# A change to a kernel

A Trainium2 kernel in raw Bass. Each change is traced through the code before it is run; then its result is given, and at the end why.

## The inputs

From the reference program:

~~~python
kernel_name = 'mk_flamingo_gated_d2_seqx_r4_f7f0a2'
~~~

The reference program's inputs, by name, type and shape:

~~~text
x: float32 [8, 256, 256]
ctx_1024: float32 [8, 120, 256]
mask_Bx1x1xS2_ff0: float32 [8, 1, 1, 120]
g_xattn: float32 [2]
g_ffn: float32 [2]
L0_xattn_Wq: float32 [256, 256]
L0_xattn_bq: float32 [256]
L0_xattn_Wk: float32 [256, 256]
L0_xattn_bk: float32 [256]
L0_xattn_Wv: float32 [256, 256]
L0_xattn_bv: float32 [256]
L0_xattn_Wo: float32 [256, 256]
L0_xattn_bo: float32 [256]
L0_ffn_router_w: float32 [256, 8]
L0_ffn_w_gate: float32 [8, 256, 688]
L0_ffn_w_up: float32 [8, 256, 688]
L0_ffn_w_down: float32 [8, 688, 256]
L1_xattn_Wq: float32 [256, 256]
L1_xattn_bq: float32 [256]
L1_xattn_Wk: float32 [256, 256]
L1_xattn_bk: float32 [256]
L1_xattn_Wv: float32 [256, 256]
L1_xattn_bv: float32 [256]
L1_xattn_Wo: float32 [256, 256]
L1_xattn_bo: float32 [256]
L1_ffn_router_w: float32 [8, 256]
L1_ffn_w1_all: float32 [8, 256, 256]
L1_ffn_w2_all: float32 [8, 256, 256]
~~~

## The kernel

This version passes the check below. Parts that the changes do not touch are left out, as marked.

~~~python
from contextlib import ExitStack
import concourse.bass as bass
from concourse import mybir
F32 = mybir.dt.float32
BF16 = mybir.dt.bfloat16
I32 = mybir.dt.int32
U32 = mybir.dt.uint32
ALU = mybir.AluOpType
ACT = mybir.ActivationFunctionType
X = mybir.AxisListType.X
P = 128
NEG = -1000000000.0
def need(eng, sem, value):
    if not isinstance(value, int) or value > 0:
        eng.wait_ge(sem, value)
def apart(eng, passed, *waits):
    for sem, v in waits:
        need(eng, sem, v)
    if any(not isinstance(v, int) for _, v in waits):
        eng.sem_inc(passed, 1)
def flamingo_kernel(nc, x, ctx_rows, mask, g_xattn, g_ffn, attn_w, attn_b, router_w, experts, out):
    NB, S, D = x.shape
    K = ctx_rows.shape[1]
    H = 16
    DH = D // H
    HP = P // DH
    KT = D // P
    NT = NB * S // P
    QT = S // P
# ... lines 30 to 32 left out
    TOPK = 2
    HID = [experts[0][0].shape[2], experts[1][0].shape[2]]
    KD = [-(-h // P) for h in HID]
    ROWS = NT * P * TOPK
    EARLY = 5
    N1 = -(-(EARLY * NT * P // NB * TOPK - NE * (P - 1)) // P)
    HALF = P // 2
    most = {x: min(NE, (ROWS // P - x) * P // (HALF + 1)) for x in range(ROWS // P - NE + 1, ROWS // P + 1)}
    FULL = min(f for f in range(ROWS // P) if all(2 * max(x - f, 0) + n <= NE for x, n in most.items()))
    BLOCKS = FULL + NE
# ... lines 43 to 46 left out
    DX = D + 2
    UPW = [2 * HID[0], HID[1]]
    EW = [KT * UPW[l] + KD[l] * D for l in range(2)]
    U3 = 3
    RING = 12
    NSEM = 6
    UX = (U3, RING)
    assert BLOCKS % RING == 0 and RING % NSEM == 0 and U3 < NSEM
    assert QT == 2 and KT == 2 and N1 < BLOCKS
    xs_dram = nc.dram_tensor("xs_dram", [NE * REGION + P, DX], F32, kind="Internal").ap()
    ys_dram = nc.dram_tensor("ys_dram", [ROWS + BLOCKS * P, D], F32, kind="Internal").ap()
    es = ExitStack()
    with es:
        def sb(name, shape, dt=F32):
            return es.enter_context(nc.sbuf_tensor(name, shape, dt))
        def sem(name):
            return es.enter_context(nc.semaphore(name))
        x_sb = sb("x_sb", [P, NT, D])
        w_all = sb("w_all", [P, NE * EW[0]])
        w_att = sb("w_att", [P, 4, KT, D])
# ... lines 67 to 71 left out
        bv = sb("bv", [P, D])
        bo = sb("bo", [P, D])
        bo_rows = sb("bo_rows", [P, D], BF16)
        gates = sb("gates", [P, 4])
        tg = sb("tg", [P, 4])
        mask3 = sb("mask3", [P, NB, K], BF16)
        mask_col = sb("mask_col", [P, NB])
        kv_at = (NE - 1) * EW[0]
        kT_all = w_all[:, kv_at:kv_at + NB * KT * K].rearrange("p (b m k) -> p b m k", b=NB, m=KT)
        v_early = sb("v_early", [P, 2, HP, 3, DH])
        v_late = w_all[:, kv_at + NB * KT * K:kv_at + NB * KT * K + (NB - 2) * HP * 3 * DH].rearrange(
# ... lines 83 to 85 left out
        ctx_sb = q_flat[:, 0:NB * D].rearrange("p (b d) -> p b d", b=NB)
        ctxT = w_all[:, (NE - 2) * EW[0]:(NE - 2) * EW[0] + KT * NB * K].rearrange("p (k b n) -> p k b n", k=KT, b=NB)
# ... lines 88 to 92 left out
        xn2 = sb("xn2", [P, 6, DX])
        share = sb("share", [P, 3968])
        probs = share[:, 0:2048].rearrange("p (h g j q) -> p h g j q", h=2, g=2, j=4)
        ctx_n = share[:, 3072:3328]
        mT = share[:, 3328:3392].bitcast(BF16)
        xn2T = share[:, 3456:3712].rearrange("p (k n) -> p k n", k=KT)
        xn1 = share[:, 2048:2560].rearrange("p (t d) -> p t d", t=QT)
        xn1T = share[:, 2560:3072].rearrange("p (k s) -> p k s", k=KT)
        act_sb = share[:, 0:688]
        h_sb = share[:, 688:1376]
# ... lines 103 to 108 stand in the diff
        ring_at = NE * EW[1] + NB * QT * TOPK * D
        y_ring = w_all[:, ring_at:ring_at + RING * D].rearrange("p (u d) -> p u d", u=RING)
        xg_ring = w_all[:, (NE - 3) * EW[0]:(NE - 3) * EW[0] + RING * DX].rearrange("p (u d) -> p u d", u=RING)
        assert ring_at + RING * D <= (NE - 3) * EW[0]
        xn2T_last = q_flat[:, 1280:1280 + KT * P].rearrange("p (k n) -> p k n", k=KT)
        zrow = q_flat[:, 2 * KT * 2 * S - DX:2 * KT * 2 * S]
        yg = w_all[:, NE * EW[1]:NE * EW[1] + NB * QT * TOPK * D].rearrange("p (b t k d) -> p b t k d", b=NB, t=QT, k=TOPK)
        mask_at = (NE - 3) * EW[0]
        mask_f = w_all[:, mask_at:mask_at + NB * K].rearrange("p (b k) -> p b k", b=NB)
        mask_hi = w_all[:, mask_at + NB * K:mask_at + NB * K + NB * K // 2].bitcast(BF16).rearrange("p (b k) -> p b k", b=NB)
        ctx_q = sb("ctx_q", [P, 2 * (2 * P + DH)])
        recT = sb("recT", [P, 2, 8])
        st1 = sb("st1", [P, 2, QT, 6])
        mv1 = sb("mv1", [P, 2, QT, 2])
        ve1 = sb("ve1", [P, 2, QT])
        rstd1 = sb("rstd1", [P, 2, QT])
        nm1 = sb("nm1", [P, 2, QT])
        st2 = sb("st2", [P, QT, 6])
        mv2 = sb("mv2", [P, QT, 2])
        ve2 = sb("ve2", [P, QT])
        rstd2 = sb("rstd2", [P, QT])
        nm2 = sb("nm2", [P, QT])
        full_e = share[:, 2048:2048 + NE * NT].rearrange("p (e t) -> p e t", e=NE)
        full_c = share[:, 2176:2176 + NE * NE].rearrange("p (e f) -> p e f", e=NE)
        full_j = share[:, 2240:2240 + N1 * NE].rearrange("p (j e) -> p j e", e=NE)
        full_n, full_at, full_u = (share[:, 2400 + n * NE:2400 + (n + 1) * NE] for n in range(3))
        full_x, full_t = (share[:, 2432 + n * N1:2432 + (n + 1) * N1] for n in range(2))
# ... lines 136 to 148 left out
        be = sb("be", [P, BLOCKS])
        tokid = sb("tokid", [P, NT])
        spare = sb("spare", [P, BLOCKS])
# ... lines 152 to 157 left out
        prod = sb("prod", [P, 2, TOPK, NE])
        idxf = sb("idxf", [P, 2, TOPK])
        top8 = sb("top8", [P, NT, 8])
        onehot = sb("onehot", [P, 2, TOPK, NE])
        maskb = sb("maskb", [P, 2, NE], BF16)
        cumb = sb("cumb", [P, NE], BF16)
        slotf = sb("slotf", [P, 2, TOPK])
        slot_now = sb("slot_now", [P, 2, 2, TOPK], I32)
        cnt = sb("cnt", [P, NE])
        pad_i = sb("pad_i", [P, NE], I32)
        xrow_i = sb("xrow_i", [P, BLOCKS], I32)
        woff_i = sb("woff_i", [P, BLOCKS], I32)
        srow_i = sb("srow_i", [P, NE], I32)
        zsum = sb("zsum", [P, NT])
        wcomb = sb("wcomb", [P, NT, TOPK])
# ... lines 173 to 178 left out
        sel_rows = sb("sel_rows", [P, 4, K], BF16)
# ... lines 180 to 191 left out
        mhalf = sb("mhalf", [P, QT])
        ps = es.enter_context(nc.psum_tensor("ps", [P, 8, 512], F32))
# ... lines 194 to 202 left out
        L_ctx = [sem(f"ctx_loaded{h}") for h in range(2)]
        L_exp = sem("experts_loaded")
        L_last = sem("last_expert_loaded")
        L_xg = [sem(f"block_loaded{u}") for u in range(NSEM)]
        D_y = [sem(f"block_stored{u}") for u in range(NSEM)]
        D_sc = [[sem(f"tile{t}_scattered{b}") for t in range(2)] for b in range(NB)]
        D_pad = sem("pads_scattered")
        D_gl = [sem(f"results_loaded{b}") for b in range(NB)]
        D_out = [sem(f"out_stored{i}") for i in range(2)]
        C_id = sem("identity_ready")
        C_g = sem("consts_pool")
        C_sum = sem("part_rows_step")
        C_sel = sem("part_selectors_ready")
        C_mf = sem("mask_rows_zeroed")
        C_v = sem("consts_vector")
        C_a = sem("gates_ready")
# ... lines 219 to 223 left out
        p_k, p_xnT, p_q, p_v, p_ctx = (sem(n) for n in ("k_psum", "xn1T_psum", "q_psum", "v_psum", "ctxT_psum"))
# ... lines 225 to 230 left out
        a_k, a_xnT, a_q, a_ctx = (sem(n) for n in ("k_sb_ready", "xn1T_ready", "q_ready", "ctxT_ready"))
# ... lines 232 to 238 left out
        d_v = sem("values_ready")
# ... lines 240 to 257 left out
        b_x, b_up, b_h, b_hT, b_y = (sem(n) for n in ("blkT_psum", "up_psum", "h_used", "hT_psum", "y_psum"))
        e_x, e_act, e_hT, e_hTv, e_y, e_h = (sem(n) for n in ("blkT_ready", "act_ready", "hT_ready_a", "hT_ready_v", "y_ready", "h_ready"))
# ... lines 260 to 262 left out
        d_e0 = sem("first_experts_ready")
        d_xid = sem("block_tokens_read")
        g_dest = sem("block_rows_ready")
        block = es.enter_context(nc.Block())
        BANK_C = ((0, 1), (5, 7))
# ... lines 268 to 274 stand in the diff
            if G % NU == NU - 1:
                return ps[:, 5, KT * P:2 * KT * P] if G < NU else ps[:, 2, 0:KT * P]
            return ps[:, 6, 0:KT * P]
        LAST_LOGITS = ((7, 6, 3), (5, 5, 5))
        def rank_psum(B, n):
# ... lines 280 to 284 left out
        def run_blocks(l, step):
            for j in range(BLOCKS):
                step(j, j % U3, j == 0, j == BLOCKS - 1)
        J0 = (0, BLOCKS)
        def loads(l, j):
            n = [sum(1 if i < FULL else 2 for i in range(j % NSEM, z, NSEM)) for z in (BLOCKS, j + 1)]
            return n[0] * l + n[1]
        def stored(l, j):
            return D_y[j % NSEM], 16 * (BLOCKS // NSEM * l + j // NSEM + 1)
# ... lines 294 to 300 left out
        REST = HID[0] - (KD[0] - 1) * P
        LAST_K = HALF + REST
        DOWN = [[(c, c * P, P if c < KD[0] - 1 else LAST_K) for c in range(KD[0])],
                [(c, c * P, P) for c in range(KD[1])]]
        assert KD == [6, 2] and REST <= HALF and HID[1] == KD[1] * P
        WS0 = (4, BLOCKS)
        def by_weights(l, j):
            return WS0[l] <= j < FULL
# ... lines 309 to 314 stand in the diff
        stage_end = q_flat[:, 1008:1008 + KT * 3 * P].rearrange("p (k n) -> p k n", k=KT)
        assert 1008 + KT * 3 * P <= 2 * KT * 2 * S - DX
        def set_bank(j, n):
            return 3 * ((j - WS0[0]) % 2) + n
        def load_expert(eng, l, e, pace):
            loaded = L_last if l == 0 and e == NE - 1 else L_exp
            slot = w_all[:, bass.ds(e * EW[l], EW[l])]
            ups, down = experts[l][:-1], experts[l][-1]
# ... lines 323 to 327 left out
            dst = slot[:, KT * UPW[l]:EW[l]].rearrange("p (c n) -> p c n", c=KD[l])
            pace(2 if l == 0 else 1)
            if l == 0:
                eng.dma_start(dst[:, 0:KD[0] - 1, :], down[bass.ds(e, 1), 0:HID[0] - REST, :].rearrange(
                    "e (c p) n -> p (e c) n", p=P)).then_inc(loaded, 16)
                pace(3)
                eng.dma_start(dst[0:LAST_K, KD[0] - 1, :],
                              down[bass.ds(e, 1), HID[0] - LAST_K:HID[0], :].rearrange("e p n -> p (e n)")).then_inc(loaded, 16)
            else:
                eng.dma_start(dst, down[bass.ds(e, 1), :, :].rearrange("e (c p) n -> p (e c) n", p=P)).then_inc(loaded, 16)
# ... lines 338 to 343 left out
        def _(sp):
            xv = x.rearrange("b (t p) d -> p (b t) d", p=P)
            def load_att(l, i, s):
                sp.dma_start(w_att[:, i, :, :], attn_w[l][i].rearrange("(k p) n -> p k n", p=P)).then_inc(s, 16)
            def load_wo(l):
                for m in range(2):
                    sp.dma_start(w_att[64 * m:64 * m + 64, 3, :, :],
                                 attn_w[l][3][P * m:P * m + P, :].rearrange("(h r) n -> r h n", h=2)).then_inc(L_wo, 16)
            def load_ctx(h):
                sp.dma_start(ctx_sb[0:K, 4 * h:4 * h + 4, :],
# ... lines 354 to 360 left out
            sp.dma_start(bv[:, :], v_b.unsqueeze(0).to_broadcast([P, D])).then_inc(L_vr, 16)
# ... lines 362 to 364 left out
            sp.dma_start(bo[:, :], o_b.unsqueeze(0).to_broadcast([P, D])).then_inc(L_gates, 16)
# ... lines 366 to 372 left out
            for l in range(2):
                for e in range(NE - 1 if l == 0 else NE):
                    if l == 0 and e == NE - 2:
                        sp.wait_ge(p_k, 4)
                        sp.wait_ge(p_v, NB)
# ... lines 378 to 383 left out
                def load_block(j):
# ... lines 385 to 391 left out
                    n = P if j < FULL else HALF
                    sp.dma_start(block_x(l, j)[0:n, :], xs_dram[bass.ds(row, n), :]).then_inc(L_xg[j % NSEM], 16)
                    if j >= FULL:
                        row = sp.value_load(srow_i[0:1, j - FULL:j - FULL + 1], min_val=0, max_val=NE * REGION)
                        sp.dma_start(block_x(l, j)[HALF:P, :], xs_dram[bass.ds(row, HALF), :]).then_inc(L_xg[j % NSEM], 16)
# ... lines 397 to 422 left out
                if l == 0:
                    sp.dma_start(xs_dram[NE * REGION:NE * REGION + P, :], zrow).then_inc(D_pad, 16)
                    sp.dma_start(bv[:, :], v_b.unsqueeze(0).to_broadcast([P, D])).then_inc(L_b1, 16)
                    sp.dma_start(bo[:, :], o_b.unsqueeze(0).to_broadcast([P, D])).then_inc(L_b1, 16)
# ... lines 427 to 434 left out
                for j in range(FULL, BLOCKS):
# ... lines 436 to 439 left out
                        load_att(1, 1, L_wk)
                        load_att(1, 0, L_wq)
                        load_att(1, 2, L_wv)
                        load_wo(1)
# ... lines 444 to 450 stand in the diff
            ov = out.rearrange("b (t p) d -> p b t d", p=P)
            for b in range(NB):
                sp.wait_ge(d_comb, 2 * BY_V + 2 * (b + 1))
                sp.dma_start(ov[:, b, :, :], x_sb[:, 2 * b:2 * b + 2, :]).then_inc(D_out[b % 2], 16)
# ... lines 455 to 457 left out
        def _(g):
# ... lines 459 to 466 left out
            g.affine_select(out=hmask[:], in_=hmask[:], compare_op=ALU.is_ge, fill=0.0, base=0,
                            pattern=[[-DH, HP]], channel_multiplier=1).then_inc(C_g, 1)
# ... lines 469 to 471 left out
            g.affine_select(out=hmask[:], in_=hmask[:], compare_op=ALU.is_ge, fill=0.0, base=DH - 1,
                            pattern=[[DH, HP]], channel_multiplier=-1).then_inc(C_g, 1)
# ... lines 474 to 484 left out
            def late_consts():
# ... lines 486 to 495 left out
                ramp(thr_half[:], NT, HALF, HALF, 0).then_inc(C_g, 1)
                ramp(jrow[:], N1, 1, 0, 0).then_inc(C_g, 1)
                ramp(jrow_x[:], N1, P, -REGION, 0).then_inc(C_g, 1)
                ramp(tokid[:], NT, TOPK * P, 0, TOPK).then_inc(C_g, 1)
                ramp(spare[:], BLOCKS, P, ROWS, 1).then_inc(C_g, 1)
# ... lines 501 to 505 left out
            def part_consts():
# ... lines 507 to 514 left out
                g.tensor_copy(sel_rows[:, :, :], sel_sum[:, :].unsqueeze(2).to_broadcast([P, 4, K])).then_inc(C_sel, 1)
# ... lines 516 to 538 left out
            def token_numbers(B):
# ... lines 540 to 542 left out
                g.tensor_copy(xn2[:, s:s + 2, D], tokid[:, 2 * b:2 * b + 2]).then_inc(g_id, 1)
# ... lines 544 to 551 left out
            def store_block(l, j):
# ... lines 553 to 559 left out
                g.wait_ge(e_y, J + 1)
                g.indirect_dma_start(ys_dram, bass.IndirectOffsetOnAxis(ap=dest_i[:, w:w + 1], axis=0),
                                     block_y(l, j), None).then_inc(stored(l, j)[0], 16)
            for l in range(2):
# ... lines 564 to 600 left out
                def up_done(j, n):
                    g.wait_ge(b_up, 4 * j + n if l == 0 else 4 * BLOCKS + j + 1)
# ... lines 603 to 611 left out
                g.memset(zrow[:, D:D + 1], 1000000.0).then_inc(g_z, 1)
# ... lines 613 to 641 left out
        def _(a):
# ... lines 643 to 648 left out
            for g in range(4):
                a.dma_start(mask_f[Q4 * g:Q4 * g + 3, :, :], mask.unsqueeze(0).to_broadcast([3, NB, K])).then_inc(L_mask, 16)
            a.dma_start(mask_col[0:K, :], mask.rearrange("b k -> k b"), allow_slow_non_contiguous=True).then_inc(L_mcol, 16)
            a.wait_ge(C_id, 2)
            a.activation(first_act[:, :], ident[:, 0:1], ACT.Identity, scale=ident[:, 0:1])
            for l in range(2):
                def ctx_evac(h):
                    for k in range(KT):
                        a.wait_ge(p_ctx, 4 * l + 2 * h + k + 1)
                        a.copy(ctxT[:, k, 4 * h:4 * h + 4, :].rearrange("p b n -> p (b n)"),
                               ps[:, BANK_C[h][k], 0:4 * K]).then_inc(a_ctx, 1)
                def k_evac(h, m):
                    a.wait_ge(p_k, 4 * l + 2 * h + m + 1)
                    a.activation(kT_all[:, 4 * h:4 * h + 4, m, :], ps[:, BANK_K[l][h][m], 0:4 * K].rearrange("p (b n) -> p b n", b=4),
                                 ACT.Identity, bias=bk[:, l, m:m + 1]).then_inc(a_k, 1)
# ... lines 664 to 671 left out
                def xnT_evac(B, bank):
                    a.wait_ge(p_xnT, B + 1)
                    need(a, p_q, 2 * B)
                    a.copy(xn1T[:, :, :], ps[:, bank, :].rearrange("p (k n) -> p k n", k=KT)).then_inc(a_xnT, 1)
# ... lines 676 to 684 left out
                def max_evac(G):
                    a.wait_ge(p_m, G + 1)
                    need(a, p_e, G)
                    a.copy(mT, ps[:, 0, 0:P]).then_inc(a_m, 1)
                def exp(G, h):
# ... lines 690 to 694 left out
                    if l == 0:
                        a.activation(dst, src, ACT.Exp, bias=mask_col[0:K, b:b + 1]).then_inc(a_e[h], 1)
# ... lines 697 to 711 left out
                def weigh(b, k):
                    a.wait_ge(D_gl[b], 16)
# ... lines 714 to 778 left out
                def stage_weights(j, part, off):
                    src = w_all[:, bass.ds(off - EW[0], KT * UPW[0])].rearrange("p (k g n) -> p k g n", k=KT, g=2)
                    first = j == WS0[0]
                    if part == 0:
                        a.wait_ge(*((p_o, NU) if first else (b_up, 4 * (j - 1) + 1)))
                        a.copy(stage_gate[:, :, :], src[:, :, 0, 0:4 * P]).then_inc(a_stage, 1)
                    if part == 1:
                        a.wait_ge(*((p_o, NU) if first else (b_up, 4 * (j - 1) + 2)))
                        a.copy(stage_up[:, :, :], src[:, :, 1, 0:4 * P]).then_inc(a_stage, 1)
                    if part == 2:
                        a.wait_ge(*((p_lg, NU) if first else (b_up, 4 * (j - 1) + 4)))
                        for k in range(KT):
                            end = stage_end[:, k, :]
                            a.copy(end.rearrange("p (g n) -> p g n", g=3)[:, 0:3:2, :], src[:, k, :, 4 * P:5 * P])
                            i = a.copy(end[:, P:2 * P].rearrange("p (g n) -> p g n", g=2)[:, :, 0:REST], src[:, k, :, 5 * P:5 * P + REST])
# ... lines 794 to 798 left out
                def gates_by_weights(j):
                    more = j + 1 < FULL
                    if more:
                        off = stage_offset(j + 1)
# ... lines 803 to 805 left out
                    if more:
                        stage_weights(j + 1, 0, off)
                        stage_weights(j + 1, 1, off)
# ... lines 809 to 813 left out
                    a.activation(act_w[HALF:LAST_K, 5 * P:6 * P], ps[0:REST, set_bank(j, 2), P:2 * P],
                                 ACT.Silu).then_inc(e_act, 1)
                    if more:
                        stage_weights(j + 1, 2, off)
                def gates_by_tokens(j):
                    for q in range(2):
                        a.wait_ge(b_up, 4 * j + 2 * q + 1)
                        need(a, e_h, 2 * j - 1 + q)
                        a.activation(act_sb[:, 344 * q:344 * q + 344], ps[:, 2 * q, 0:344], ACT.Silu).then_inc(e_act, 1)
# ... lines 823 to 830 stand in the diff
                    else:
                        gates_by_tokens(j)
                    if j + 1 == WS0[0]:
                        off = stage_offset(j + 1)
                        for part in range(3):
                            stage_weights(j + 1, part, off)
                    if first:
# ... lines 838 to 840 left out
                    if last:
                        top_exp()
                def hT_evac(j):
                    a.wait_ge(b_hT, 2 * OLD0 + by_tokens(1, j) + 1)
                    need(a, b_y, BLOCKS + j - 1)
                    a.copy(hT[:, KD[1] * (j % 2):KD[1] * (j % 2) + KD[1], :],
                           ps[:, 4, 0:HID[1]].rearrange("p (c n) -> p c n", c=KD[1])).then_inc(e_hT, 1)
                def y_evac(j):
                    a.wait_ge(b_y, BLOCKS + j + 1)
                    if j >= RING:
                        a.wait_ge(*stored(1, j - RING))
                    a.copy(block_y(1, j), ps[:, 6, 0:D]).then_inc(e_y, 1)
                def blk1(j, u, first, last):
                    a.wait_ge(b_up, 4 * BLOCKS + j + 1)
                    a.wait_ge(e_h, 2 * BLOCKS + j - 1)
# ... lines 856 to 858 left out
                    if j >= 2:
                        y_evac(j - 2)
# ... lines 861 to 870 left out
                    if last:
                        hT_evac(j)
                        y_evac(j - 1)
                        y_evac(j)
                run_blocks(l, (blk0, blk1)[l])
        @block.vector
        def _(v):
# ... lines 878 to 891 left out
            def split_mask(piece):
                a, z = ((0, 2), (2, 4), (4, NB))[piece]
                part_f, part_hi, at_ = mask_f[:, a:z, :], mask_hi[:, a:z, :], 6 * piece
# ... lines 895 to 898 left out
                v.wait_ge(d_m, at_ + 1)
                for part in range(1, 3):
                    v.tensor_copy(part_hi, part_f).then_inc(d_m, 1)
                    v.wait_ge(d_m, at_ + 2 * part)
                    v.scalar_tensor_tensor(out=part_f, in0=part_hi, scalar=mk[:, 1:2] if part == 1 else sel[:, 2:3], in1=part_f,
                                           op0=ALU.mult, op1=ALU.add).then_inc(d_m, 1)
                    v.wait_ge(d_m, at_ + 2 * part + 1)
# ... lines 906 to 916 left out
            for l in range(2):
                def ln1_stats(B):
# ... lines 919 to 921 left out
                    need(v, a_xn1, B - 1)
                    for t in range(2):
                        v.bn_stats(st1[:, f, t, :], x_sb[:, 2 * b + t, :]).then_inc(d_st1, 1)
                    for t in range(2):
# ... lines 926 to 944 stand in the diff
                    need(v, d_part, 2 * G)
                    need(v, p_m, G)
                    v.tensor_reduce(m_part[:, 2 * h:2 * h + 2, 0:4],
                                    ps[:, 2 * h:2 * h + 2, 0:4 * K].rearrange("p g (j k) -> p g j k", j=4), X,
# ... lines 949 to 955 left out
                def divide(G):
# ... lines 957 to 960 left out
                    v.reciprocal(recT[:, :, :], ctx_q[:, DH:4 * P - DH].rearrange("p (e r) -> p e r", e=2)[:, :, 0:7 * Q4 + 1:Q4]
                                 ).then_inc(d_rec, 1)
                    v.wait_ge(d_rec, G + 1)
                    v.tensor_tensor(ctx_n.rearrange("p (n e d) -> p e n d", n=8, e=2),
                                    ctx_q[:, :].rearrange("p (e r) -> p e r", e=2)[:, :, 0:8 * Q4].rearrange(
                                        "p e (n c) -> p e n c", n=8)[:, :, :, 0:DH],
                                    recT[:, :, :].unsqueeze(3).to_broadcast([P, 2, 8, DH]), ALU.mult).then_inc(d_cn, 1)
                    v.wait_ge(d_cn, G + 1)
                    need(v, p_o, G - 1)
                    v.transpose(cT[:, G % 2, :, :].rearrange("p k q -> p (k q)"), ctx_n).then_inc(d_c, 1)
                def residual(G):
# ... lines 972 to 979 left out
                    need(v, a_xn2, G - 1)
                    v.bn_aggr(mv2[:, qt, :], st2[:, qt, :]).then_inc(d_mv2, 1)
                def logits_copy(G, bank):
                    v.wait_ge(p_lg, G + 1)
                    need(v, d_mask, G // 2)
                    v.tensor_copy(logits[:, G % 2, :], ps[:, bank, 2 * P:2 * P + NE]).then_inc(d_lg, 1)
                def route1(B):
# ... lines 987 to 995 left out
                    v.tensor_copy(idxf[:, :, :], idx8[:, :, 0:TOPK]).then_inc(d_r1, 1)
                    s = (NU * l + 2 * b) % 6
                    v.tensor_scalar(xn2[:, s:s + 2, D + 1], idx8[:, :, 0], 1.0, None, ALU.add).then_inc(d_e0, 1)
# ... lines 999 to 1001 left out
                    v.tensor_tensor(oh, iota8[:, :].unsqueeze(1).unsqueeze(1).to_broadcast([P, 2, TOPK, NE]),
                                    idxf[:, :, :].unsqueeze(3).to_broadcast([P, 2, TOPK, NE]), ALU.is_equal).then_inc(d_r1, 1)
# ... lines 1004 to 1014 left out
                def slots(B):
                    v.wait_ge(d_rk, B + 1)
                    v.tensor_tensor(prod[:, :, :, :], onehot[:, :, :, :],
                                    rk[:, :, :].unsqueeze(2).to_broadcast([P, 2, TOPK, NE]), ALU.mult).then_inc(d_r2, 1)
# ... lines 1019 to 1067 left out
                def x_evac(j):
# ... lines 1069 to 1073 left out
                    need(v, g_dest, J - RING + 1)
                    v.scalar_tensor_tensor(out=xid[:, w:w + 1], in0=rows[:, D + 1:D + 2], scalar=be[:, j:j + 1],
                                           in1=rows[:, D:D + 1], op0=ALU.not_equal, op1=ALU.add).then_inc(d_xid, 1)
                    need(v, b_up, 4 * j if l == 0 else 4 * BLOCKS + j)
                    v.tensor_copy(xgT[:, :, :], ps[:, 2 if j == 0 else 7, 0:KT * P].rearrange("p (k n) -> p k n", k=KT)).then_inc(e_x, 1)
                B0, G0 = NB * l, NU * l
                if l == 0:
# ... lines 1081 to 1085 left out
                    values(B0, 6)
                else:
                    query_bias(1)
                    v.wait_ge(L_b1, 32)
                    split_bias(1)
                    combine(0, 0)
# ... lines 1092 to 1103 stand in the diff
                if l == 0:
# ... lines 1105 to 1113 stand in the diff
                    if u + 1 < NU:
                        row_max(G + 1, 0)
                        row_max(G + 1, 1)
                        split_max(G + 1)
                    if u >= 1:
# ... lines 1119 to 1147 left out
                    if l == 0 and u in FILL_V:
                        values(B0 + FILL_V[u], 5)
# ... lines 1150 to 1152 left out
                def list_rest(part):
# ... lines 1154 to 1157 left out
                    if part == 0:
                        v.wait_ge(d_cnt, 2 * l + 2)
                        need(v, d_l2, F)
# ... lines 1161 to 1241 left out
                    if part == 10:
                        v.wait_ge(d_l2, F + 30)
                        v.tensor_reduce(be[:, FULL:BLOCKS], cmp_h, X, ALU.add).then_inc(d_l2, 1)
# ... lines 1245 to 1249 left out
                    if part == 11:
# ... lines 1251 to 1256 left out
                        v.tensor_scalar(be[HALF:P, FULL:BLOCKS], iota8[HALF:P, :], 1.0, None, ALU.add).then_inc(d_l2, 1)
# ... lines 1258 to 1278 left out
                def y_evac(j):
                    v.wait_ge(b_y, j + 1)
                    if j >= U3:
                        v.wait_ge(*stored(0, j - U3))
                    if j == 0:
                        v.wait_ge(d_c, NU)
                    v.tensor_copy(block_y(0, j), ps[:, 6, 0:D]).then_inc(e_y, 1)
# ... lines 1286 to 1335 left out
                def by_weights0(j):
# ... lines 1337 to 1339 left out
                    v.wait_ge(b_y, j)
                    v.tensor_tensor(hT[:, 0:4, :], act_w[:, 0:4 * P].rearrange("p (c n) -> p c n", c=4),
# ... lines 1342 to 1344 left out
                    v.tensor_tensor(hT[:, 4, :], act_w[:, 4 * P:5 * P], ps[:, set_bank(j, 2), 2 * P:3 * P], ALU.mult)
                    v.tensor_tensor(hT[HALF:LAST_K, 5, :], act_w[HALF:LAST_K, 5 * P:6 * P], ps[HALF:LAST_K, set_bank(j, 2), P:2 * P],
                                    ALU.mult).then_inc(e_h, 1)
                    y_evac(j - 1)
                    beside0(j)
                def blk0(j, u, first, last):
# ... lines 1351 to 1353 left out
                    if first:
# ... lines 1355 to 1358 left out
                    for q in range(2):
                        v.wait_ge(e_act, 2 * j + q + 1)
                        v.wait_ge(b_up, 4 * j + 2 * q + 2)
                        need(v, b_hT, 2 * by_tokens(0, j))
                        v.tensor_tensor(h_sb[:, 344 * q:344 * q + 344], act_sb[:, 344 * q:344 * q + 344],
                                        ps[:, 2 * q + 1, 0:344], ALU.mult).then_inc(e_h, 1)
                    if first:
# ... lines 1366 to 1380 stand in the diff
                    if not last:
                        if j + 1 == N1:
                            v.wait_ge(d_l2, LIST2 + 17)
                        if j + 1 == FULL:
                            v.wait_ge(d_l2, 2 * LIST2)
                        x_evac(j + 1)
                    v.wait_ge(e_act, 2 * BLOCKS + j + 1)
# ... lines 1388 to 1396 left out
        def _(t):
            t.wait_ge(C_id, 2)
            for l in range(2):
                def ctx_t(h):
                    t.wait_ge(L_ctx[h], 16 * l + 16)
                    for k in range(KT):
                        for b in range(4 * h, 4 * h + 4):
                            i = t.transpose(ps[:, BANK_C[h][k], (b % 4) * K:(b % 4 + 1) * K], ctx_sb[0:K, b, k * P:(k + 1) * P],
                                            ident[0:K, 0:K])
                        i.then_inc(p_ctx, 1)
                def k_proj(h, m):
                    t.wait_ge(a_ctx, 4 * l + 2 * h + 2)
                    for k in range(KT):
                        i = t.matmul(ps[:, BANK_K[l][h][m], 0:4 * K], w_att[:, 1, k, m * P:(m + 1) * P],
# ... lines 1411 to 1422 stand in the diff
                        for q in range(QT):
                            i = t.transpose(ps[:, bank, k * S + q * P:k * S + (q + 1) * P], xn1[:, q, k * P:(k + 1) * P], ident[:, :])
                    i.then_inc(p_xnT, 1)
                def q_proj(B, m, bank):
                    t.wait_ge(a_xnT, B + 1)
                    for k in range(KT):
                        i = t.matmul(ps[:, bank, 0:S], w_att[:, 0, k, m * P:(m + 1) * P], xn1T[:, k, :],
                                     start=(k == 0), stop=(k == KT - 1))
                    i.then_inc(p_q, 1)
                def scores(G):
                    b, qt, f = G % NU // 2, G % 2, G // 2 % 2
                    t.wait_ge(a_q, G // 2 + 1)
                    t.wait_ge(a_k, 4 * l + 2 * (b // 4) + 2)
                    if l == 0:
                        for g in range(4):
                            rows = slice(Q4 * g, Q4 * g + Q4)
                            t.matmul(ps[:, g, 0:4 * K].rearrange("p (j k) -> p j k", j=4), ones[rows, :],
                                     mask3[rows, b:b + 1, :].to_broadcast([Q4, 4, K]), start=True, stop=False)
                    for j in range(4):
                        for g in range(4):
                            rows = slice(Q4 * g, Q4 * g + Q4)
                            i = t.matmul(ps[:, g, j * K:(j + 1) * K], qT[rows, f, j // 2, j % 2, qt * P:(qt + 1) * P],
                                         kT_all[rows, b, j // 2, :], start=(l == 1), stop=(l == 1 or j == 3))
                    i.then_inc(p_s, 1)
                def shifted(G):
                    b, qt, f = G % NU // 2, G % 2, G // 2 % 2
                    t.wait_ge(a_m, G + 1)
                    for m in range(KT):
                        for g in range(4):
                            rows = slice(Q4 * g, Q4 * g + Q4)
                            t.matmul(ps[0:K, 4 + g, 2 * m * P:2 * (m + 1) * P].rearrange("p (e q) -> p e q", e=2),
                                     kT_all[rows, b, m, :], qT[rows, f, m, :, qt * P:(qt + 1) * P], start=True, stop=False)
                        for j in (2 * m, 2 * m + 1):
                            for g in range(4):
                                rows = slice(Q4 * g, Q4 * g + Q4)
                                i = t.matmul(ps[0:K, 4 + g, j * P:(j + 1) * P], sel_rows[rows, j, :], mT[rows, :],
# ... lines 1459 to 1465 left out
                def values(G, h):
                    b = G % NU // 2
                    t.wait_ge(a_e[h], G + 1)
                    if h == 0:
                        t.wait_ge(d_v, G // 2 + 1)
                    for e in range(2):
                        for qd in range(4):
                            m, g = qd // 2, qd % 2
                            n = HP * m + 4 * h + 2 * g + e
                            i = t.matmul(ps[Q4 * qd:Q4 * qd + Q4, 4, (2 * e + h) * P:(2 * e + h + 1) * P],
                                         value_rows(b)[:, n // 2, e:e + 2, :].rearrange("p s d -> p (s d)"),
                                         probs[0:K, h, g, 2 * m + e, :], start=True, stop=True)
                    i.then_inc(p_pv[h], 1)
# ... lines 1479 to 1489 left out
                def route(G, bank):
                    t.wait_ge(a_x2, G + 1)
                    xT = xn2T_last if G % NU >= NU - 2 else xn2T
                    for k in range(KT):
                        i = t.matmul(ps[:, bank, 2 * P:2 * P + NE], xT[:, k, :], wr[:, l, k, :], start=(k == 0), stop=(k == KT - 1))
                    i.then_inc(p_lg, 1)
                def ranks(B):
                    t.wait_ge(d_mask, B + 1)
                    need(t, d_cum, 2 * B)
# ... lines 1499 to 1508 left out
                def block_t(j):
                    t.wait_ge(L_xg[j % NSEM], 16 * loads(l, j))
                    need(t, e_x, J0[l] + j)
# ... lines 1512 to 1514 left out
                def idle_products(n, bank):
                    for _ in range(n):
                        t.matmul(ps[:, bank, 0:4 * K], ident_b[:, :], sel_rows[:, :, :].rearrange("p j k -> p (j k)"),
                                 start=True, stop=True)
                B0, G0 = NB * l, NU * l
                if l == 0:
# ... lines 1521 to 1528 left out
                    k_proj(0, 0)
                    x_t(B0, 2)
                    k_proj(0, 1)
# ... lines 1532 to 1535 left out
                    v_proj(B0, 6)
                    t.wait_ge(C_g, 13)
                    t.wait_ge(d_m, 6)
                    scores(G0)
                    t.wait_ge(a_k, 2)
                    v_proj(B0 + 1, 4)
                    t.wait_ge(d_v, 1)
                    x_t(B0 + 1, 6)
# ... lines 1544 to 1578 stand in the diff
                t.wait_ge(*((L_vr, 32) if l == 0 else (L_small1, 48)))
                for u in range(NU):
                    b, even, nxt = at(u)
                    B, G = B0 + b, G0 + u
                    if u + 1 < NU:
# ... lines 1584 to 1602 left out
                    if l == 0 and u == 0:
                        t.wait_ge(a_ctx, 4)
                        t.wait_ge(d_v, 2)
                    if l == 1 and u == 0:
                        t.wait_ge(d_v, 2 * NB)
                    if l == 0 and u - 1 in FILL_V:
                        t.wait_ge(d_v, FILL_V[u - 1] + 1)
                    if l == 0 and u - 1 in (2, 3):
                        t.wait_ge(a_k, u)
# ... lines 1612 to 1631 left out
                    values(G, 0)
# ... lines 1633 to 1660 left out
                def up(j, off):
                    t.wait_ge(e_x, J0[l] + j + 1)
                    for n, (bank, col, w) in enumerate(UP[l]):
                        if l == 0:
                            need(t, e_h, 2 * j - 1 + n // 2) if n % 2 else need(t, e_act, 2 * j - 1 + n // 2)
                        else:
                            t.wait_ge(e_act, 2 * BLOCKS + j - 1)
                            bank = j % 2
# ... lines 1669 to 1672 left out
                        for k in range(KT):
                            r = P if j < FULL else HALF
                            i = t.matmul(ps[0:r, bank, 0:w], xgT[:, k, 0:r], w_all[:, bass.ds(off + (k * UPW[l] + col - EW[l]), w)],
                                         start=(k == 0), stop=(k == KT - 1))
                            if j >= FULL:
                                at_ = (j - FULL) * EW[l] + k * UPW[l] + col
                                i = t.matmul(ps[HALF:P, bank, 0:w], xgT[:, k, HALF:P], w_all[:, at_:at_ + w],
                                             start=(k == 0), stop=(k == KT - 1))
                        i.then_inc(b_up, 1)
                def up_by_weights(j):
# ... lines 1683 to 1685 left out
                    def chunk(n, at_, stage, c):
                        for k in range(KT):
                            i = t.matmul(ps[:, set_bank(j, n), at_ * P:(at_ + 1) * P], stage[:, k, c * P:(c + 1) * P], xgT[:, k, :],
# ... lines 1689 to 1702 left out
                def h_t0(j):
                    t.wait_ge(e_h, 2 * j + 2)
                    if j == 0:
                        t.wait_ge(d_ct, NU)
                    need(t, e_hT, by_tokens(0, j))
                    for c, at_, _ in DOWN[0]:
                        if c == 4:
                            i.then_inc(b_hT, 1)
                            need(t, e_hTv, by_tokens(0, j))
                            if j == 0:
                                t.wait_ge(d_o, G1 + 1)
                            if j == 1:
                                t.wait_ge(a_x2, G1 + 1)
                        n = min(P, HID[0] - at_)
                        i = t.transpose(ps[0:n, 4 + c // 4, (c % 4) * P:(c % 4 + 1) * P], h_sb[:, at_:at_ + n], ident[:, :])
                    i.then_inc(b_hT, 1)
                def h_t1(j):
                    t.wait_ge(e_h, 2 * BLOCKS + j + 1)
                    t.wait_ge(e_hT, OLD0 + by_tokens(1, j))
# ... lines 1722 to 1728 stand in the diff
                        t.wait_ge(e_hT, OLD0 * l + by_tokens(l, j) + 1)
                    if l == 0 and not by_weights(0, j):
                        t.wait_ge(e_hTv, by_tokens(0, j) + 1)
                    need(t, e_y, J0[l] + j)
                    if j == 0:
# ... lines 1734 to 1740 stand in the diff
                        if j >= FULL:
                            at_ = (j - FULL) * EW[l] + KT * UPW[l] + c * D
                            i = t.matmul(ps[HALF:P, 6, 0:D], h[:, HALF:P], w_all[0:r, at_:at_ + D],
                                         start=(c == 0), stop=(c == KD[l] - 1))
                    i.then_inc(b_y, 1)
# ... lines 1746 to 1751 left out
                offs = {}
                def blk0(j, u, first, last):
                    offs[j] = weights(j) if j else first_off
                    if not first and not by_weights(0, j - 1):
                        h_t0(j - 1)
# ... lines 1757 to 1767 left out
                    else:
                        up(j, offs[j])
                    if j == 0:
                        x2_t(G1 - 1)
                        out_proj(G1)
                        t.wait_ge(d_lg, G1 - 1)
                    if j == 1:
                        t.wait_ge(e_hTv, 1)
# ... lines 1776 to 1785 stand in the diff
                    up(j, offs[j])
                    if j == 0:
                        x2_t(G1 - 1)
                    if not last:
                        block_t(j + 1)
# ... lines 1791 to 1794 left out
                    if j >= 2:
                        down(j - 2, offs[j - 2])
# ... lines 1797 to 1807 left out
                    if last:
                        h_t1(j)
                        down(j - 1, offs[j - 1])
                        down(j, offs[j])
                run_blocks(l, (blk0, blk1)[l])
def kernel(**inputs):
# ... lines 1814 to 1818 left out
    def dram(name, a):
        a = np.ascontiguousarray(a)
        arrays[name] = a
        return nc.dram_tensor(name, a.shape, mybir.dt.from_np(a.dtype), kind="ExternalInput").ap()
    I = {k: np.asarray(v) for k, v in inputs.items()}
    attn_w, attn_b, router_w, experts = [], [], [], []
    for l in range(2):
        ws = [I[f"L{l}_xattn_W{c}"] for c in "qkvo"]
        attn_w.append([dram(f"w{c}{l}", w.T if l else w) for c, w in zip("qkvo", ws)])
        bs = [I[f"L{l}_xattn_b{c}"] for c in "qkvo"]
# ... lines 1829 to 1840 left out
~~~

## The check

Each version is built for the chip and then run in the instruction-level simulator with its race detector on. The run must end, and the outputs must be finite and agree with the reference within bounds. A version can fail by a data race, a semaphore race, a deadlock, NaN or inf, wrong values, a read of memory that it has not written, or a refusal by the build. The simulator fills memory that was never written with NaN and refuses most reads of bytes that still belong to an earlier tile. The race detector takes semaphore waits and drains, with what follows from them, as order. Queue order serves between TensorE's matmuls and transposes, except in the row-tile case below; on another engine it does not order a compute instruction's write after an earlier compute instruction's read, whatever the distance. It also counts as data races, when nothing orders them, two engines on one PSUM bank and 32-partition quadrant, reads included; two matmuls from different row tiles of one tiling mode into one bank and quadrant; and two Pool instructions in which different Q7 cores both read or both write the same 16 partitions, the cores being counted from each operand's start partition. A wait on an engine's compute instruction covers its earlier compute instructions. Most reads of SBUF or PSUM bytes last written under another tensor's name are refused, padding included.

## Change 1, to the kernel above

~~~diff
--- before.py
+++ after.py
@@ -103,6 +103,7 @@
         act_pair = share[:, 0:2 * HID[1]].rearrange("p (f n) -> p f n", f=2)
         h_pair = share[:, 688:688 + 2 * HID[1]].rearrange("p (f n) -> p f n", f=2)
         hT = share[:, 1376:2144].rearrange("p (c n) -> p c n", c=6)
+        hT_last = share[:, 2144:2912].rearrange("p (c n) -> p c n", c=6)
         xgT = share[:, 2144:2400].rearrange("p (k n) -> p k n", k=KT)
         xg = share[:, 2400:2400 + U3 * DX].rearrange("p (u d) -> p u d", u=U3)
         y_sb = share[:, 3174:3174 + U3 * D].rearrange("p (u d) -> p u d", u=U3)
@@ -268,7 +269,7 @@
         BANK_K = (((4, 5), (7, 7)), ((4, 2), (0, 1)))
         def value_rows(b):
             return v_early[0:K, b, :, :, :] if b < 2 else v_late[0:K, b - 2, :, :, :]
-        BANK_V = (6, 7, 5)
+        PAIR_V = (6, 7, 5, 4)
         def out_psum(G):
             return ps[:, (5, 2)[G // NU], 0:D] if G % NU == NU - 1 else ps[:, 1, 0:D]
         def x2_psum(G):
@@ -309,6 +310,9 @@
         def by_tokens(l, j):
             return len([i for i in range(j) if not by_weights(l, i)])
         OLD0 = by_tokens(0, BLOCKS)
+        assert (BLOCKS - 1) % U3 == U3 - 1 and 2144 + 6 * P <= 2400 + (U3 - 1) * DX
+        def h_cols(l, j):
+            return hT_last if l == 0 and j == BLOCKS - 1 else hT
         act_w = share[:, 0:KD[0] * P]
         stage_gate = w_att[:, 0:2, :, :].rearrange("p a k n -> p (a k n)").rearrange("p (k n) -> p k n", k=KT)
         stage_up = w_att[:, 2:4, :, :].rearrange("p a k n -> p (a k n)").rearrange("p (k n) -> p k n", k=KT)
@@ -444,7 +448,11 @@
                     load_block(j)
                 for j in range(BLOCKS - NSEM, BLOCKS):
                     sp.wait_ge(*stored(l, j))
-                for b in range(NB):
+                for t in range(QT):
+                    sp.dma_start(yg[:, 0, t, :, :].rearrange("p k d -> p (k d)"),
+                                 ys_dram[t * P * TOPK:(t + 1) * P * TOPK, :].rearrange(
+                                     "(p k) d -> p (k d)", k=TOPK)).then_inc(D_gl[0], 16)
+                for b in range(1, NB):
                     sp.dma_start(yg[:, b, :, :, :].rearrange("p t k d -> p t (k d)"),
                                  ys_dram[b * QT * P * TOPK:(b + 1) * QT * P * TOPK, :].rearrange(
                                      "(t p k) d -> p t (k d)", t=QT, k=TOPK)).then_inc(D_gl[b], 16)
@@ -823,8 +831,9 @@
                     if j < 2:
                         x2_evac(G1 - 1 + j)
                     a.wait_ge(b_hT, 2 * by_tokens(0, j) + 1)
-                    need(a, b_y, j)
-                    a.copy(hT[:, 0:4, :], ps[:, 4, 0:4 * P].rearrange("p (c n) -> p c n", c=4)).then_inc(e_hT, 1)
+                    if j < BLOCKS - 1:
+                        need(a, b_y, j)
+                    a.copy(h_cols(0, j)[:, 0:4, :], ps[:, 4, 0:4 * P].rearrange("p (c n) -> p c n", c=4)).then_inc(e_hT, 1)
                 def blk0(j, u, first, last):
                     if by_weights(0, j):
                         gates_by_weights(j)
@@ -926,19 +935,22 @@
                         v.wait_ge(d_st1, 2 * B + t + 1)
                         v.bn_aggr(mv1[:, f, t, :], st1[:, f, t, :]).then_inc(d_mv1, 1)
                 def combine(L, b):
-                    v.wait_ge(D_gl[b], 16 * (L + 1))
+                    if b:
+                        v.wait_ge(D_gl[b], 16 * (L + 1))
                     for k in range(TOPK):
                         for t in range(2):
+                            if b == 0 and k == 0:
+                                v.wait_ge(D_gl[0], 32 * L + 16 * (t + 1))
                             if k:
                                 v.wait_ge(d_c1, 2 * (BY_V * L + b) + t + 1)
                             xt = x_sb[:, 2 * b + t, :]
                             v.scalar_tensor_tensor(out=xt, in0=yg[:, b, t, k, :], scalar=wcomb[:, 2 * b + t, k:k + 1],
                                                    in1=xt, op0=ALU.mult, op1=ALU.add).then_inc(d_comb if k else d_c1, 1)
-                def values(B, bank):
+                def values(B, bank, at_=0):
                     b = B % NB
                     v.wait_ge(p_v, B + 1)
                     v.wait_ge(*((L_vr, 16) if l == 0 else (L_b1, 32)))
-                    v.tensor_tensor(value_rows(b)[:, :, 0:3:2, :], ps[0:K, bank, 0:D].rearrange("p (g s d) -> p g s d", s=2, d=DH),
+                    v.tensor_tensor(value_rows(b)[:, :, 0:3:2, :], ps[0:K, bank, at_ * D:(at_ + 1) * D].rearrange("p (g s d) -> p g s d", s=2, d=DH),
                                     bv[0:K, :].rearrange("p (g s d) -> p g s d", s=2, d=DH), ALU.add).then_inc(d_v, 1)
                 def row_max(G, h):
                     v.wait_ge(p_s, G + 1)
@@ -1092,12 +1104,12 @@
                     v.wait_ge(d_comb, 2)
                     ln1_stats(B0)
                     for b in range(4):
-                        values(B0 + b, BANK_V[b % 3])
+                        values(B0 + b, PAIR_V[b // 2], b % 2)
                     combine(0, 1)
                     v.wait_ge(d_comb, 4)
                     ln1_stats(B0 + 1)
-                    for b in range(4, 6):
-                        values(B0 + b, BANK_V[b % 3])
+                    for b in range(4, NB):
+                        values(B0 + b, PAIR_V[b // 2], b % 2)
                 row_max(G0, 0)
                 row_max(G0, 1)
                 split_max(G0)
@@ -1105,9 +1117,6 @@
                     v.wait_ge(L_mcol, 16)
                     v.tensor_scalar(mask_col[0:K, :], mask_col[0:K, :], NEG, None, ALU.mult).then_inc(C_v, 2)
                     values(B0 + 1, 4)
-                else:
-                    values(B0 + 6, 4)
-                    values(B0 + 7, 5)
                 for u in range(NU):
                     b, even, nxt = at(u)
                     B, G = B0 + b, G0 + u
@@ -1366,15 +1375,17 @@
                         residual(G1)
                     if not last:
                         next_x(j)
-                    if not first:
+                    if not first and not last:
                         y_evac(j - 1)
                     v.wait_ge(b_hT, 2 * by_tokens(0, j) + 2)
-                    need(v, b_y, j)
-                    v.tensor_copy(hT[:, 4, :], ps[:, 5, 0:P])
-                    if first:
-                        v.memset(hT[0:HALF, 5, :], 0.0)
-                    v.tensor_copy(hT[HALF:LAST_K, 5, :], ps[0:REST, 5, P:2 * P]).then_inc(e_hTv, 1)
+                    if not last:
+                        need(v, b_y, j)
+                    v.tensor_copy(h_cols(0, j)[:, 4, :], ps[:, 5, 0:P])
+                    if first or last:
+                        v.memset(h_cols(0, j)[0:HALF, 5, :], 0.0)
+                    v.tensor_copy(h_cols(0, j)[HALF:LAST_K, 5, :], ps[0:REST, 5, P:2 * P]).then_inc(e_hTv, 1)
                     if last:
+                        y_evac(j - 1)
                         y_evac(j)
                     beside0(j)
                 def blk1(j, u, first, last):
@@ -1411,12 +1422,14 @@
                                      ctxT[:, k, 4 * h:4 * h + 4, :].rearrange("p b n -> p (b n)"),
                                      start=(k == 0), stop=(k == KT - 1))
                     i.then_inc(p_k, 1)
-                def v_proj(B, bank):
-                    b = B % NB
-                    t.wait_ge(a_ctx, 4 * l + 2 * (b // 4) + 2)
-                    for k in range(KT):
-                        i = t.matmul(ps[0:K, bank, 0:D], ctxT[:, k, b, :], w_att[:, 2, k, :], start=(k == 0), stop=(k == KT - 1))
-                    i.then_inc(p_v, 1)
+                def v_proj(B, bank, n=1):
+                    t.wait_ge(a_ctx, 4 * l + 2 * ((B + n - 1) % NB // 4) + 2)
+                    for at_ in range(n):
+                        b = (B + at_) % NB
+                        for k in range(KT):
+                            i = t.matmul(ps[0:K, bank, at_ * D:(at_ + 1) * D], ctxT[:, k, b, :], w_att[:, 2, k, :],
+                                         start=(k == 0), stop=(k == KT - 1))
+                    i.then_inc(p_v, n)
                 def x_t(B, bank):
                     t.wait_ge(a_xn1, B + 1)
                     for k in range(KT):
@@ -1544,35 +1557,27 @@
                     ctx_t(1)
                 else:
                     t.wait_ge(e_x, BLOCKS)
-                    t.wait_ge(e_y, BLOCKS)
                     ctx_t(0)
                     ctx_t(1)
                     t.wait_ge(L_wk, 32)
-                    k_proj(0, 0)
-                    k_proj(0, 1)
-                    t.wait_ge(a_ctx, 4 * l + 4)
-                    k_proj(1, 0)
-                    k_proj(1, 1)
+                    for h in range(2):
+                        for m in range(KT):
+                            k_proj(h, m)
                     t.wait_ge(L_wv, 32)
+                    t.wait_ge(e_y, BLOCKS)
                     t.wait_ge(C_vz, 1)
-                    for b in range(3):
-                        v_proj(B0 + b, BANK_V[b])
-                    t.wait_ge(d_v, B0 + 1)
-                    v_proj(B0 + 3, BANK_V[0])
+                    for n in range(NB // 2):
+                        if n == 3:
+                            t.wait_ge(a_k, 4 * l + 1)
+                        v_proj(B0 + 2 * n, PAIR_V[n], 2)
                     t.wait_ge(L_wq, 32)
                     t.wait_ge(a_k, 4 * l + 4)
                     x_t(B0, 2)
-                    t.wait_ge(d_v, B0 + 2)
-                    v_proj(B0 + 4, BANK_V[1])
-                    t.wait_ge(d_v, B0 + 3)
-                    v_proj(B0 + 5, BANK_V[2])
                     for m in range(KT):
                         q_proj(B0, m, (3, 1)[m])
                     scores(G0)
-                    t.wait_ge(d_v, B0 + 6)
+                    t.wait_ge(d_v, B0 + 2)
                     x_t(B0 + 1, 6)
-                    v_proj(B0 + 6, 4)
-                    v_proj(B0 + 7, 5)
                 if l == 0:
                     t.wait_ge(C_sel, 2)
                 max_t(G0)
@@ -1722,7 +1727,7 @@
                     for c in range(KD[1]):
                         i = t.transpose(ps[:, 4, c * P:(c + 1) * P], h_pair[:, j % 2, c * P:(c + 1) * P], ident[:, :])
                     i.then_inc(b_hT, 1)
-                def down(j, off):
+                def down(j, off, between=None):
                     if by_weights(l, j):
                         t.wait_ge(e_h, 2 * j + 2 if l == 0 else 2 * BLOCKS + j + 1)
                     else:
@@ -1734,7 +1739,9 @@
                         t.wait_ge(*((d_lg, G1) if l == 0 else (a_x2, G1)))
                     for c, _, r in DOWN[l]:
                         n = P if j < FULL else HALF
-                        h = hT[0:r, c + KD[1] * (j % 2) * l, :]
+                        if c == KD[0] // 2 and between is not None:
+                            between()
+                        h = h_cols(l, j)[0:r, c + KD[1] * (j % 2) * l, :]
                         i = t.matmul(ps[0:n, 6, 0:D], h[:, 0:n],
                                      w_all[0:r, bass.ds(off + (KT * UPW[l] + c * D - EW[l]), D)],
                                      start=(c == 0), stop=(c == KD[l] - 1))
@@ -1776,10 +1783,10 @@
                         x2_t(G1)
                     if not last:
                         block_t(j + 1)
-                    if not first:
+                    if not first and not last:
                         down(j - 1, offs[j - 1])
                     if last:
-                        h_t0(j)
+                        down(j - 1, offs[j - 1], lambda: h_t0(j))
                         down(j, offs[j])
                 def blk1(j, u, first, last):
                     offs[j] = weights(j) if j else first_off
~~~

### Trace

**Step 1. The hunks in order.**
- `hT_last` is a new view of `share` columns 2144:2912, under the `share` name.
- `BANK_V` becomes `PAIR_V = (6, 7, 5, 4)`: PSUM banks for pairs of value projections.
- An assert and `h_cols` select `hT_last` for layer 0, block BLOCKS-1.
- sp: the load of `yg[:, 0]` becomes two DMAs, one per t, each adding 16 to `D_gl[0]`; batches 1 and up keep one DMA each.
- ACT `hT` evacuation: the last block drops `need(a, b_y, j)` and writes `h_cols`.
- V `combine`: for b == 0 it waits on `D_gl[0]` at `32 * L + 16 * (t + 1)`. `values` gains `at_`.
- V layer-1 prologue: values 0..3, then 4..7, from paired banks. The two later calls for values 6 and 7 go.
- V `blk0`: the last block copies to `hT_last`, clears its lower rows, and does `y_evac(j - 1)` afterwards.
- PE: `v_proj` takes n batches; the layer-1 prologue is reordered; `down` takes `between`; in the last block `h_t0(j)` runs inside `down(j - 1)`.

**Step 2. Do the bytes of `hT_last` collide with live data?** With D = 256, DX = 258. `xgT` is 2144:2400, and xg slots 0, 1, 2 start at 2400, 2658 and 2916. `hT_last` ends at 2912. BLOCKS is a multiple of 12, so the last block sits in slot 2, outside the view, and both assert terms hold (2912 <= 2916).

ACT writes columns 2144:2656 after `b_hT` from `h_t0(last)`. On the PE queue that follows `up(last)`, which reads `xgT`, and all of the `block_t` reads of slots 0 and 1.

V writes 2656:2912. Slot 0's id columns 2656 and 2657 were read by V itself in `x_evac(BLOCKS-3)`, and queue order alone does not cover a write after a read there. However, `up` waits `t.wait_ge(e_x, J0[l] + j + 1)`, and V then waits for `b_hT` from PE work behind it. That round trip orders the read before the write.

**Step 3. Are all rows of `hT_last` written before `down(last)` reads them?** The act width gives HID[0] = 688, so REST = 48 and LAST_K = 112. Chunks 0..3 come from ACT, chunk 4 from V. Chunk 5 rows 0:64 come from the memset, now under `if first or last`, and rows 64:112 from the copy that increments `e_hTv`. `down` reads `[0:112]` of chunk 5 and waits on both `e_hT` and `e_hTv`. Nothing is unwritten.

**Step 4. Can the last block deadlock?** Let j = BLOCKS-1. PE `down(j-1)` needs `e_y >= j-1`, which `y_evac(j-2)` gives in V's previous block. After chunks 0..2 (`c == KD[0] // 2` is 3), `h_t0(j)` waits `e_h >= 2j+2`; V produces that from `up(j)`, already queued. V then waits for `b_hT`, copies, and only then runs `y_evac(j-1)`, waiting `b_y >= j`, which `down(j-1)` supplies without needing V's copies. `down(j)` needs `e_y >= j`, then `y_evac(j)` follows. No cycle.

The transposes write banks 4 and 5 while the sum is open in bank 6, so `has_written` in bank 6 is untouched.

**Step 5. When does layer 1 overwrite `hT_last`?** `xn1` (2048:2560) depends on `combine(0, 0)`, which waits on DMAs issued after `sp.wait_ge(*stored(l, j))` for the final blocks. Those stores follow `b_y` of the last block. Its reads are over.

**Step 6. Is the later `t.wait_ge(e_y, BLOCKS)` safe?** `ctx_t` writes banks 0, 1, 5 and 7; layer-1 `k_proj` writes 4, 2, 0 and 1. Banks 0..3 were released by `e_h` in `h_t0(last)`, banks 4 and 5 by `e_hT` and `e_hTv` in `down(last)`, bank 7 by `e_x`. Bank 6, which `y_evac` reads, is first written by `v_proj` pair 0, behind the moved wait. `k_proj(1, ...)` waits `a_ctx >= 4+2+2 = 8`, so banks 0 and 1 are evacuated. ACT's ctxT writes follow `p_ctx`, behind all of the old weight reads on PE.

**Step 7. Pairs of values.** Pair n puts two 256-column results in one 512-column bank. The second `start` clears bits, not data, and the first group is finished, so nothing is lost. `p_v` rises 8→10→12→14→16; `values(8)` waits for 9 and `values(9)` for 10, both met by the pair's completion. An increment of 2 on a compute instruction already occurs in `.then_inc(C_v, 2)`, which builds.

Banks 7 and 5 were context banks, covered by `a_ctx` 8. Bank 4 held `k_proj(0,0)`, covered by `a_k >= 5` if ACT evacuates that one first; the ACT call order is left out. `x_t(B0 + 1, 6)` waits `d_v >= 10`, meaning values 8 and 9 have left bank 6. That same `x_t` needs `a_xn1` for B0+1, which follows V's values 0..3, freeing bank 7. Values 4..7 precede `row_max(G0, 0)` on V, and the loop still has `t.wait_ge(d_v, 2 * NB)`. No fault appears here in the printed lines.

**Step 8. The split load: does 16 on `D_gl[0]` mean that t = 0 has landed?** sp issues, with no wait between:
`for t in range(QT): sp.dma_start(yg[:, 0, t, ...], ...).then_inc(D_gl[0], 16)`.

For L = 0, `combine(0, 0)` at k = 0, t = 0 waits `D_gl[0] >= 16` and then reads `yg[:, 0, 0, 0, :]`. For t = 1 it waits for 32. For L = 1 the values are 48 and 64; both totals are right.

The intermediate value is the trouble. The Trainium skill's DMA page says each DMA's 16 is a set of separate +1s from engines that finish independently, and that with two DMAs in flight on one semaphore a wait for the first one's count can pass on the second one's early engines. It also denies FIFO completion per issuing engine. So 16 may be, for example, 15 from t = 0 plus 1 from t = 1, or any such mix. The `>= 16` wait can be met by different increments, and `scalar_tensor_tensor` can read part of the tile before it lands. V waits for nothing else that orders the t = 0 DMA.

**Step 9. Does a neighbouring line close it?** The other prefetches wait for complete totals: `16 * loads(l, j)` counts both halves, and `D_sc` has one semaphore per tile. `L_vr` is waited for at 16 and at 32, but the second load and what gates it are left out, so it settles nothing. No wait on sp separates the two loads. ACT's `a.wait_ge(D_gl[b], 16)` in `weigh` has the same weakness if ever called with b = 0; its callers are left out.

**Step 10. Weighing.** The last-block reordering, `hT_last` and the paired value banks all close. What remains is the partial wait on `D_gl[0]`, first met at layer 0's `combine(0, 0)` and present whatever the schedule, because both DMAs are outstanding on one semaphore. The forecast is a semaphore race on `D_gl[0]`, with the unordered `yg` read as its consequence.

Verdict before the run: it fails with a semaphore race (chance of passing: 13 in 100).

### Result

The version failed with a semaphore race.

~~~text
SemaphoreRace: DVE (I-7629) waits for semaphore $148 results_loaded0 >= 16, which can be met by SP (I-941) (incremented it to 16) and also by SP (I-942) (incremented it to 32): on hardware the wait may pass after either.
~~~

## Trying a fix

Step 8 found this: `v.wait_ge(D_gl[0], 32 * L + 16 * (t + 1))` is the DVE wait for `results_loaded0 >= 16`, and the two loads are SP I-941 and I-942. A repair can use separate counts; `L_mcol`, finished after one early load, can carry the second.

~~~diff
--- before.py
+++ after.py
@@ -452,5 +452,5 @@
                     sp.dma_start(yg[:, 0, t, :, :].rearrange("p k d -> p (k d)"),
                                  ys_dram[t * P * TOPK:(t + 1) * P * TOPK, :].rearrange(
-                                     "(p k) d -> p (k d)", k=TOPK)).then_inc(D_gl[0], 16)
+                                     "(p k) d -> p (k d)", k=TOPK)).then_inc((D_gl[0], L_mcol)[t], 16)
                 for b in range(1, NB):
                     sp.dma_start(yg[:, b, :, :, :].rearrange("p t k d -> p t (k d)"),
@@ -941,5 +941,5 @@
                         for t in range(2):
                             if b == 0 and k == 0:
-                                v.wait_ge(D_gl[0], 32 * L + 16 * (t + 1))
+                                v.wait_ge((D_gl[0], L_mcol)[t], 16 * (L + 1 + t))
                             if k:
                                 v.wait_ge(d_c1, 2 * (BY_V * L + b) + t + 1)
~~~

Each load now has its own count: `D_gl[0]` reaches 16 and 32, `L_mcol` reaches 32 and 48 above the mask column's 16. The new increments follow DVE's early wait for 16, and layer 1's follow layer 0's combine. No semaphore is added. Risks are a left-out second load on `L_mcol`, a left-out wait on `D_gl[0]` meant for both halves, a refusal of increments from two queues, or a fault hidden so far. A pass is likely. Chance of passing: 80 in 100.

The patched version passed the check.

The run confirms that separate counts satisfy the check; the patched version was not run on a chip. The patch cures the fault and keeps the split load, both early waits and the rest of the change. It ties the second tile to a mask semaphore, so any later load on `L_mcol` would have to be counted in. That `L_mcol` has just one earlier load is read from the printed lines alone; the forecast names a left-out second load as a risk.

## Why change 1 failed

The rule comes from the Trainium skill's DMA page: two DMAs in flight on one semaphore can each supply part of a count, so only the full total proves that data has landed.

Before the change, one DMA per layer fed `D_gl[0]`, and V waited for `16 * (L + 1)`, a full total. With the change, the layer 1 wait for 48 of 64 had the same flaw as the one that the message names.

A chip could read stale data too: the page reports stale partitions observed on trn2, in one test program, with such waits. In this kernel `scalar_tensor_tensor` could read part of `yg[:, 0, 0, ...]` before it lands; not run.

The trace in hindsight. Step 8 decided it: "So 16 may be, for example, 15 from t = 0 plus 1 from t = 1". Its totals of 32 and 64 are sound waits; 16 and 48 are not.

Step 7 left ACT's call order for bank 4 open, and step 9 left the callers of `weigh` and the gating of `L_vr` open, all on left-out lines. The patched version keeps the paired banks, `hT_last` and the reordered last block and passes, which settles those doubts for the simulator only. It leaves `weigh` as it was.

To carry over. When one DMA is split into two that share a semaphore with no wait between them, check every wait on it: a value below the sum of what is in flight does not prove that the first part landed, so, unless the waiting engine has waited for something else that orders the first part, each part that is waited for separately needs its own count, on a semaphore with nothing else in flight that the wait leaves uncounted.
